# A change to a kernel

A Trainium2 kernel in Tile for eight cores. Each change is traced through the code before it is run; then its result is given, and at the end why.

## The reference

~~~python
import numpy as np
import jax
import jax.numpy as jnp
def _softmax(x, axis=-1):
    return jax.nn.softmax(x, axis=axis)
def _gelu(x):
    return jax.nn.gelu(x, approximate=True)
def _silu(x):
    return jax.nn.silu(x)
def _sigmoid(x):
    return jax.nn.sigmoid(x)
def _layernorm(x, axis=-1, eps=1e-05):
    m = jnp.mean(x, axis=axis, keepdims=True)
    v = jnp.var(x, axis=axis, keepdims=True)
    return (x - m) / jnp.sqrt(v + eps)
def _scatter_add(tgt, idx, src, axis=0):
    return tgt.at[idx].add(src)
def _segment_sum(src, seg, n):
    return jax.ops.segment_sum(src, seg, n)
kernel_name = 'mk_adj_resnorm_d1_adj_r2_84101d'
def setup_float32(seed: int=0):
    np.random.seed(seed)
    _w = jnp.asarray
    def _rec_inputs():
        import jax
        import jax.numpy as jnp
        _gk = jax.random.key(0)
        x = -0.0005207 + 1.001 * jax.random.normal(jax.random.fold_in(_gk, 1), (4096, 128), jnp.float32)
        _a = jax.random.bernoulli(jax.random.fold_in(_gk, 2), 0.00195312, (4096, 4096))
        _a = jnp.logical_or(_a, jnp.swapaxes(_a, -1, -2))
        _a = jnp.logical_or(_a, jnp.eye(4096, dtype=bool))
        _af = _a.astype(jnp.float32)
        _af = _af * jax.random.uniform(jax.random.fold_in(_gk, 3), (4096, 4096), jnp.float32, 0.05, 5.41998)
        adj = _af
        return (x, adj)
    x, adj = _rec_inputs()
    def _L0_gnn_setup():
        import jax, jax.numpy as jnp
        import numpy as np
        N = 4096
        C = 128
        key = jax.random.key(0)
        k1, k2, k3 = jax.random.split(key, 3)
        x = jax.random.normal(k1, (N, C), dtype=jnp.float32)
        evals = jax.random.uniform(k2, (N,), dtype=jnp.float32)
        evecs = jax.random.normal(k3, (N, N), dtype=jnp.float32)
        t = jnp.ones((1,), dtype=jnp.float32)
        return {'x': x, 'evals': evals, 'evecs': evecs, 't': t}
    _L0_gnn_all = _L0_gnn_setup()
    _L0_gnn_in = {k: v for k, v in _L0_gnn_all.items() if k in ('evals', 't')}
    del _L0_gnn_all
    return {'x': x, 'adj': adj, 'L0_gnn_evals': _L0_gnn_in['evals'], 'L0_gnn_t': _L0_gnn_in['t']}
def reference_float32(x, adj, L0_gnn_evals, L0_gnn_t):
    import jax
    import jax.numpy as jnp
    def _L0_gnn_ref(x, evals, evecs, t):
        import jax, jax.numpy as jnp
        import numpy as np
        N = 4096
        C = 128
        t_eff = jnp.clip(t[0], 1e-08, None)
        x_spec = jnp.einsum('nk,nc->kc', evecs, x)
        coefs = jnp.exp(-evals * t_eff)[:, None]
        out = jnp.einsum('nk,kc->nc', evecs, coefs * x_spec)
        return out
    x = _layernorm(x + _L0_gnn_ref(x, L0_gnn_evals, adj, L0_gnn_t), axis=-1)
    return x
_drawn_inputs = setup_float32
def setup_float32(seed=0):
    import zlib
    import numpy as np
    out = dict(_drawn_inputs(seed))
    spreads = {}
    factors = {}
    for name, (base, spread) in spreads.items():
        noise = np.random.default_rng([zlib.crc32(name.encode()), seed]).standard_normal(out[name].shape)
        drawn = base * np.exp(spread * noise) if base else spread * noise
        out[name] = jnp.asarray(drawn.astype(out[name].dtype))
    for name, factor in factors.items():
        out[name] = (out[name] * factor).astype(out[name].dtype)
    return out
def setup_inputs():
    return {k: jnp.asarray(v).astype(jnp.bfloat16) for k, v in setup_float32(0).items()}
def reference(**inputs):
    out = reference_float32(**{k: v.astype(jnp.float32) for k, v in inputs.items()})
    return jax.tree.map(lambda v: v.astype(jnp.bfloat16), out)
~~~

## The kernel

This version passes the check below.

~~~python
from concourse import mybir, bass
from concourse import masks
from concourse.kernels.custom_comms.mesh import tile_mesh_alltoall_device, tile_mesh_allgather_device
FP32 = mybir.dt.float32
BF16 = mybir.dt.bfloat16
ACT = mybir.ActivationFunctionType
ALU = mybir.AluOpType
AX = ("core_a", "core_b", "hbm")
def input_shard_spec():
    return {"adj": (None, AX), "L0_gnn_evals": (AX,)}
def kernel(tc, ins, outs):
    nc = tc.nc
    x, adj, ev, t = ins["x"], ins["adj"], ins["L0_gnn_evals"], ins["L0_gnn_t"]
    out = outs[0]
    GROUPS = [list(range(8))]
    NJ = 32
    with (
        tc.tile_pool(name="big", bufs=1) as big,
        tc.tile_pool(name="ps_t", bufs=3, space=bass.MemoryType.PSUM) as ps_t,
        tc.tile_pool(name="ps_x", bufs=1, space=bass.MemoryType.PSUM) as ps_x,
        tc.tile_pool(name="ps_o", bufs=3, space=bass.MemoryType.PSUM) as ps_o,
    ):
        xv = x.rearrange("(p j) c -> p j c", p=128)
        av = adj.rearrange("(p j) k -> p j k", p=128)
        pid = nc.sync.partition_id()
        tb = big.tile([4, 1], BF16, name="tb")
        evs = big.tile([4, 128], BF16, name="evs")
        nc.scalar.dma_start(out=evs[:], in_=ev.rearrange("(q k) -> q k", q=4))
        nc.scalar.dma_start(out=tb[:], in_=t[:].unsqueeze(0).broadcast_to([4, 1]))
        x_sb = []
        a_sb = []
        G = 4
        for g in range(NJ // G):
            xt = big.tile([128, G, 128], BF16, name=f"x{g}")
            at = big.tile([128, G, 512], BF16, name=f"a{g}")
            nc.sync.dma_start(out=xt[:], in_=xv[:, g * G:(g + 1) * G, :])
            nc.sync.dma_start(out=at[:], in_=av[:, g * G:(g + 1) * G, :])
            x_sb.append(xt)
            a_sb.append(at)
        ident = big.tile([128, 128], BF16, name="ident")
        masks.make_identity(nc, ident[:])
        identf = big.tile([4, 4], FP32, name="identf")
        nc.vector.tensor_copy(identf[:], ident[0:4, 0:4])
        tf = big.tile([4, 1], FP32, name="tf")
        nc.vector.tensor_scalar(out=tf[:], in0=tb[:], scalar1=1e-8, scalar2=None, op0=ALU.max)
        et = big.tile([4, 128], FP32, name="et")
        nc.vector.tensor_scalar(out=et[:], in0=evs[:], scalar1=tf[:], scalar2=None, op0=ALU.mult)
        ex = big.tile([4, 128], FP32, name="ex")
        nc.scalar.activation(out=ex[:], in_=et[:], func=ACT.Exp, scale=-1.0)
        eps = big.tile([128, 1], FP32, name="eps")
        nc.vector.memset(eps[:], 1e-5)
        dummy = big.tile([4, 128], FP32, name="dummy")
        nc.scalar.activation(out=dummy[:], in_=ex[:], func=ACT.Sqrt)
        xs_ps = ps_x.tile([128, 4, 128], FP32, name="xs_ps")
        cps = ps_x.tile([128, 4], FP32, name="cps")
        nc.tensor.matmul(cps[:], lhsT=ex[:], rhs=identf[:], start=True, stop=True)
        coef = big.tile([128, 4], FP32, name="coef")
        nc.vector.tensor_copy(coef[:], cps[:])
        aT = [big.tile([128, 2, 4, 128], BF16, name=f"aT{h}") for h in range(NJ // 2)]
        for j in range(NJ):
            at, xt, jj = a_sb[j // G], x_sb[j // G], j % G
            if j % 2 == 0:
                tp = ps_t.tile([128, 2, 4, 128], BF16, name="tp")
            for q in range(4):
                lhsT = at[:, jj, q * 128:(q + 1) * 128]
                nc.tensor.matmul(xs_ps[:, q, :], lhsT=lhsT, rhs=xt[:, jj, :],
                                 start=(j == 0 and q == 0), stop=(j == NJ - 1), skip_group_check=True)
                nc.tensor.transpose(tp[:, j % 2, q, :], lhsT, ident[:])
            if j % 2 == 1:
                h = j // 2
                if h % 2 == 0:
                    nc.vector.tensor_copy(aT[h][:], tp[:])
                else:
                    nc.scalar.copy(aT[h][:], tp[:])
        y = big.tile([128, 4, 128], BF16, name="y")
        for q in range(4):
            nc.vector.tensor_scalar(out=y[:, q, :], in0=xs_ps[:, q, :], scalar1=coef[:, q:q + 1], scalar2=None, op0=ALU.mult)
        part = big.tile([128, 8, 512], BF16, name="part")
        for r in range(8):
            op = ps_o.tile([128, 4, 128], FP32, name="op")
            for jj in range(4):
                j = r * 4 + jj
                for q in range(4):
                    nc.tensor.matmul(op[:, jj, :], lhsT=aT[j // 2][:, j % 2, q, :], rhs=y[:, q, :], start=(q == 0), stop=(q == 3))
            src = op[:].rearrange("p a b -> p (a b)")
            if r % 2 == 0:
                nc.vector.tensor_copy(part[:, r, :], src)
            else:
                nc.scalar.copy(part[:, r, :], src)
        recv = big.tile([128, 8, 512], BF16, name="recv")
        tile_mesh_alltoall_device(tc, recv[:], part[:], replica_groups=GROUPS)
        xr = big.tile([128, 4, 128], BF16, name="xr")
        nc.sync.dma_start(out=xr[:], in_=xv[:, bass.ds(pid * 4, 4), :])
        acc = ps_o.tile([128, 4, 128], FP32, name="op")
        af = acc[:].rearrange("p a b -> p (a b)")
        nc.tensor.matmul(af, lhsT=ident[:], rhs=xr[:].rearrange("p a b -> p (a b)"), start=True, stop=False)
        for r in range(8):
            nc.tensor.matmul(af, lhsT=ident[:], rhs=recv[:, r, :], start=False, stop=(r == 7))
        st = big.tile([128, 4, 6], FP32, name="st")
        mv = big.tile([128, 4, 2], FP32, name="mv")
        rs = big.tile([128, 4], FP32, name="rs")
        res = big.tile([128, 512], BF16, name="res")
        for jj in range(4):
            nc.vector.bn_stats(st[:, jj, :], acc[:, jj, :])
            nc.vector.bn_aggr(mv[:, jj, :], st[:, jj, :])
        nc.scalar.activation(out=rs[:], in_=mv[:, :, 1], func=ACT.Sqrt, bias=eps[:])
        nc.vector.reciprocal(rs[:], rs[:])
        for jj in range(4):
            nc.vector.tensor_scalar(out=res[:, jj * 128:(jj + 1) * 128], in0=acc[:, jj, :], scalar1=mv[:, jj, 0:1], scalar2=rs[:, jj:jj + 1],
                                    op0=ALU.subtract, op1=ALU.mult)
        every = big.tile([128, 8, 512], BF16, name="every")
        tile_mesh_allgather_device(tc, every[:], res[:], "R p f -> S p R f", replica_groups=GROUPS)
        nc.sync.dma_start(out=out.rearrange("(p f) c -> p (f c)", p=128), in_=every[:].rearrange("p a b -> p (a b)"))
~~~

## The check

Each version is built for the chip and then run in the instruction-level simulator with its race detector on. The run must end, and the outputs must be finite and agree with the reference within bounds. A version can fail by a data race, a semaphore race, a deadlock, NaN or inf, wrong values, a read of memory that it has not written, or a refusal by the build. The simulator fills memory that was never written with NaN and refuses most reads of bytes that still belong to an earlier tile. Tile gives a tile its slot at its first write; tiles of one tag take their slots in the order in which the code first writes them, while other ready work may be reordered; a deadlock over slots is found when the kernel is built. The race detector takes semaphore waits and drains, with what follows from them, as order. Queue order serves between TensorE's matmuls and transposes, except in the row-tile case below; on another engine it does not order a compute instruction's write after an earlier compute instruction's read, whatever the distance. It also counts as data races, when nothing orders them, two engines on one PSUM bank and 32-partition quadrant, reads included; two matmuls from different row tiles of one tiling mode into one bank and quadrant; and two Pool instructions in which different Q7 cores both read or both write the same 16 partitions, the cores being counted from each operand's start partition. A wait on an engine's compute instruction covers its earlier compute instructions. Most reads of SBUF or PSUM bytes last written under another tensor's name are refused, padding included.

## Change 1, to the kernel above

~~~diff
--- before.py
+++ after.py
@@ -1,113 +1,207 @@
 from concourse import mybir, bass
 from concourse import masks
-from concourse.kernels.custom_comms.mesh import tile_mesh_alltoall_device, tile_mesh_allgather_device
+from concourse.libnrt import PhysicalAddress, get_dma_mask_from_physical, logical_to_physical_core_id
 FP32 = mybir.dt.float32
 BF16 = mybir.dt.bfloat16
 ACT = mybir.ActivationFunctionType
 ALU = mybir.AluOpType
-AX = ("core_a", "core_b", "hbm")
+ET = mybir.EngineType
 def input_shard_spec():
-    return {"adj": (None, AX), "L0_gnn_evals": (AX,)}
+    return {
+        "x": ("core_a", None),
+        "adj": ("core_a", ("core_b", "hbm")),
+        "L0_gnn_evals": (("core_b", "hbm"),),
+    }
+def peer(arm, rank):
+    lg = arm.logical - arm.logical % 8 + rank
+    phys = logical_to_physical_core_id(lg, arm.node_id_4, trn_type="TRN2")
+    return PhysicalAddress.from_phys(phys), get_dma_mask_from_physical(arm.pa.phys, phys)
+def engines_of(mask, lo, n):
+    found = [e for e in range(16) if mask >> e & 1][lo:lo + n]
+    assert len(found) == n
+    return sum(1 << e for e in found)
 def kernel(tc, ins, outs):
     nc = tc.nc
     x, adj, ev, t = ins["x"], ins["adj"], ins["L0_gnn_evals"], ins["L0_gnn_t"]
     out = outs[0]
-    GROUPS = [list(range(8))]
-    NJ = 32
+    PSUM = bass.MemoryType.PSUM
     with (
         tc.tile_pool(name="big", bufs=1) as big,
-        tc.tile_pool(name="ps_t", bufs=3, space=bass.MemoryType.PSUM) as ps_t,
-        tc.tile_pool(name="ps_x", bufs=1, space=bass.MemoryType.PSUM) as ps_x,
-        tc.tile_pool(name="ps_o", bufs=3, space=bass.MemoryType.PSUM) as ps_o,
+        tc.tile_pool(name="ps_x", bufs=2, space=PSUM) as ps_x,
+        tc.tile_pool(name="ps_y", bufs=1, space=PSUM) as ps_y,
+        tc.tile_pool(name="ps_o", bufs=1, space=PSUM) as ps_o,
     ):
         xv = x.rearrange("(p j) c -> p j c", p=128)
         av = adj.rearrange("(p j) k -> p j k", p=128)
         pid = nc.sync.partition_id()
         tb = big.tile([4, 1], BF16, name="tb")
-        evs = big.tile([4, 128], BF16, name="evs")
-        nc.scalar.dma_start(out=evs[:], in_=ev.rearrange("(q k) -> q k", q=4))
-        nc.scalar.dma_start(out=tb[:], in_=t[:].unsqueeze(0).broadcast_to([4, 1]))
-        x_sb = []
-        a_sb = []
-        G = 4
-        for g in range(NJ // G):
-            xt = big.tile([128, G, 128], BF16, name=f"x{g}")
-            at = big.tile([128, G, 512], BF16, name=f"a{g}")
-            nc.sync.dma_start(out=xt[:], in_=xv[:, g * G:(g + 1) * G, :])
-            nc.sync.dma_start(out=at[:], in_=av[:, g * G:(g + 1) * G, :])
-            x_sb.append(xt)
-            a_sb.append(at)
+        evs = big.tile([4, 256], BF16, name="evs")
+        x_sb, a_sb = [], [[None] * 4 for _ in range(4)]
+        for g in range(4):
+            for jx in range(4):
+                at = big.tile([128, 4, 256], BF16, name=f"a{g}_{jx}")
+                nc.sync.dma_start(out=at[:], in_=av[:, jx * 4:(jx + 1) * 4, g * 256:(g + 1) * 256])
+                a_sb[g][jx] = at
+                if g == 0:
+                    xt = big.tile([128, 4, 128], BF16, name=f"x{jx}")
+                    nc.sync.dma_start(out=xt[:], in_=xv[:, jx * 4:(jx + 1) * 4, :])
+                    x_sb.append(xt)
+                if g == 0 and jx == 1:
+                    nc.scalar.dma_start(out=evs[:], in_=ev.rearrange("(g k) -> g k", g=4))
+                    nc.scalar.dma_start(out=tb[:], in_=t[:].unsqueeze(0).broadcast_to([4, 1]))
+        xr = big.tile([128, 512], BF16, name="xr")
+        xrv = x.rearrange("(a m j) c -> m a (j c)", a=4, m=128)
+        nc.sync.dma_start(out=xr[:], in_=xrv[:, bass.ds(pid % 4, 1), :].squeeze(1))
         ident = big.tile([128, 128], BF16, name="ident")
         masks.make_identity(nc, ident[:])
+        sel = big.tile([128, 4, 32], BF16, name="sel")
+        nc.gpsimd.memset(sel[:], 0.0)
+        for b in range(4):
+            nc.gpsimd.affine_select(out=sel[:], in_=sel[:], compare_op=ALU.not_equal, fill=1.0,
+                                    base=-32 * b, pattern=[[0, 4], [-1, 32]], channel_multiplier=1)
+        selv = sel[:].rearrange("p a b -> p (a b)")
         identf = big.tile([4, 4], FP32, name="identf")
-        nc.vector.tensor_copy(identf[:], ident[0:4, 0:4])
-        tf = big.tile([4, 1], FP32, name="tf")
-        nc.vector.tensor_scalar(out=tf[:], in0=tb[:], scalar1=1e-8, scalar2=None, op0=ALU.max)
-        et = big.tile([4, 128], FP32, name="et")
-        nc.vector.tensor_scalar(out=et[:], in0=evs[:], scalar1=tf[:], scalar2=None, op0=ALU.mult)
-        ex = big.tile([4, 128], FP32, name="ex")
-        nc.scalar.activation(out=ex[:], in_=et[:], func=ACT.Exp, scale=-1.0)
-        eps = big.tile([128, 1], FP32, name="eps")
-        nc.vector.memset(eps[:], 1e-5)
-        dummy = big.tile([4, 128], FP32, name="dummy")
-        nc.scalar.activation(out=dummy[:], in_=ex[:], func=ACT.Sqrt)
-        xs_ps = ps_x.tile([128, 4, 128], FP32, name="xs_ps")
-        cps = ps_x.tile([128, 4], FP32, name="cps")
-        nc.tensor.matmul(cps[:], lhsT=ex[:], rhs=identf[:], start=True, stop=True)
-        coef = big.tile([128, 4], FP32, name="coef")
-        nc.vector.tensor_copy(coef[:], cps[:])
-        aT = [big.tile([128, 2, 4, 128], BF16, name=f"aT{h}") for h in range(NJ // 2)]
-        for j in range(NJ):
-            at, xt, jj = a_sb[j // G], x_sb[j // G], j % G
-            if j % 2 == 0:
-                tp = ps_t.tile([128, 2, 4, 128], BF16, name="tp")
-            for q in range(4):
-                lhsT = at[:, jj, q * 128:(q + 1) * 128]
-                nc.tensor.matmul(xs_ps[:, q, :], lhsT=lhsT, rhs=xt[:, jj, :],
-                                 start=(j == 0 and q == 0), stop=(j == NJ - 1), skip_group_check=True)
-                nc.tensor.transpose(tp[:, j % 2, q, :], lhsT, ident[:])
-            if j % 2 == 1:
-                h = j // 2
-                if h % 2 == 0:
-                    nc.vector.tensor_copy(aT[h][:], tp[:])
+        nc.gpsimd.tensor_copy(identf[:], ident[0:4, 0:4])
+        mine = [big.tile([128, 2, 128], BF16, name=f"mine{g}") for g in range(4)]
+        theirs = [big.tile([128, 2, 128], BF16, name=f"theirs{g}") for g in range(4)]
+        yrep = [[big.tile([128, 2, 2, 128], BF16, name=f"yrep{g}_{b}") for b in range(2)] for g in range(4)]
+        T = [big.tile([128, 4, 4, 32, 4], FP32, name=f"T{g}") for g in range(4)]
+        part = big.tile([128, 4, 512], BF16, name="part")
+        recv = big.tile([128, 4, 512], BF16, name="recv")
+        every = big.tile([128, 8, 512], BF16, name="every")
+        res = big.tile([128, 512], BF16, name="res")
+        coef = big.tile([128, 2, 4], FP32, name="coef")
+        o_ps = [ps_o.tile([128, 4, 128], FP32, name=f"o{a}") for a in range(4)]
+        xs_ps = [None] * 4
+        with (
+            tc.manual_schedule(engines={ET.PE, ET.DVE, ET.Activation}),
+            tc.collective(replica_groups=[list(range(8))], shared_outs=[*(th[:] for th in theirs), recv[:], every[:]], sems=6) as cc,
+        ):
+            zero = big.tile([128, 512], BF16, name="zero")
+            nc.vector.memset(zero[:], 0.0)
+            eps = big.tile([128, 1], FP32, name="eps")
+            nc.vector.memset(eps[:], 1e-5)
+            def warm(n):
+                wp = ps_y.tile([128, 512], FP32, name="yA")
+                for _ in range(n):
+                    nc.tensor.matmul(wp[:], lhsT=zero[:, 0:128], rhs=zero[:], start=True, stop=True)
+            def s1(g, jx):
+                if jx == 0:
+                    xs_ps[g] = ps_x.tile([128, 2, 128], FP32, name="xs")
+                for J in range(4):
+                    for e in range(2):
+                        nc.tensor.matmul(xs_ps[g][:, e, :], lhsT=a_sb[g][jx][:, J, e::2], rhs=x_sb[jx][:, J, :],
+                                         start=(jx == 0 and J == 0 and e == 0), stop=(jx == 3 and J == 3), skip_group_check=True)
+                src = a_sb[g][jx][:].rearrange("p j k -> p (j k)").bitcast(FP32).rearrange("p (j q i) -> p j q i", j=4, q=4)
+                nc.vector.transpose(T[g][:, :, :, :, jx], src)
+            def exchange(g):
+                nc.scalar.activation(out=mine[g][:, 0, :], in_=xs_ps[g][:, 0, :], func=ACT.Copy, scale=coef[:, 0, g:g + 1])
+                nc.scalar.activation(out=mine[g][:, 1, :], in_=xs_ps[g][:, 1, :], func=ACT.Copy, scale=coef[:, 1, g:g + 1])
+                for arm in tc.SwitchCoreId([ET.Pool], n=256):
+                    pa, mask = peer(arm, arm.logical % 8 ^ 4)
+                    cc.remote_dma(theirs[g][:], mine[g][:], remote_sem=cc.sems[g], pid=pa.pnc, routing_id=pa.rid,
+                                  dma_engine_mask=engines_of(mask, 0, 8))
+                cc.wait_inc(cc.sems[g], 8, acquire=[theirs[g][:]])
+            def replicate(g):
+                y = [ps_y.tile([128, 2, 2, 128], FP32, name=n) for n in ("yA", "yB")]
+                for k, src in enumerate((mine[g], theirs[g])):
+                    for qq in range(4):
+                        rows = slice(32 * qq, 32 * qq + 32)
+                        nc.tensor.matmul(y[qq % 2][:, qq // 2, :, :].rearrange("p e c -> p (e c)"), lhsT=selv[rows, :],
+                                         rhs=src[rows, :, :].rearrange("p e c -> p (e c)"),
+                                         start=(k == 0 and qq < 2), stop=(k == 1), tile_position=(32 * qq, 0), skip_group_check=True)
+                nc.vector.tensor_copy(yrep[g][0][:], y[0][:])
+                nc.scalar.copy(yrep[g][1][:], y[1][:])
+            def s2(g, J):
+                for qq in range(4):
+                    for e in range(2):
+                        for a in range(4):
+                            rows = slice(32 * a, 32 * a + 32)
+                            w = T[g][rows, J, qq, :, :].rearrange("p m n -> p (m n)").bitcast(BF16)
+                            nc.tensor.matmul(o_ps[a][:, J, :], lhsT=w[:, e::2], rhs=yrep[g][qq % 2][rows, qq // 2, e, :],
+                                             start=(g == 0 and J == 0 and qq == 0 and e == 0), stop=(g == 3 and qq == 3 and e == 1),
+                                             tile_position=(32 * a, 0), skip_group_check=True)
+            warm(8)
+            s1(0, 0)
+            s1(0, 1)
+            tf = big.tile([4, 1], FP32, name="tf")
+            nc.vector.tensor_scalar(out=tf[:], in0=tb[:], scalar1=1e-8, scalar2=None, op0=ALU.max)
+            et = big.tile([4, 256], FP32, name="et")
+            nc.vector.tensor_scalar(out=et[:], in0=evs[:], scalar1=tf[:], scalar2=None, op0=ALU.mult)
+            ex = big.tile([4, 256], FP32, name="ex")
+            nc.scalar.activation(out=ex[:], in_=et[:], func=ACT.Exp, scale=-1.0)
+            cps = ps_y.tile([128, 2, 4], FP32, name="yB")
+            for e in range(2):
+                nc.tensor.matmul(cps[:, e, :], lhsT=ex[:, e::2], rhs=identf[:], start=True, stop=True)
+            nc.vector.tensor_copy(coef[:], cps[:])
+            dummy = big.tile([4, 256], FP32, name="dummy")
+            nc.scalar.activation(out=dummy[:], in_=ex[:], func=ACT.Sqrt)
+            s1(0, 2)
+            s1(0, 3)
+            exchange(0)
+            for jx in range(3):
+                s1(1, jx)
+            replicate(0)
+            s1(1, 3)
+            exchange(1)
+            for jx in range(4):
+                s1(2, jx)
+                s2(0, jx)
+                if jx == 2:
+                    replicate(1)
+            exchange(2)
+            for jx in range(4):
+                s1(3, jx)
+                s2(1, jx)
+                if jx == 2:
+                    replicate(2)
+            exchange(3)
+            for J in range(4):
+                s2(2, J)
+            replicate(3)
+            for J in range(4):
+                s2(3, J)
+            for a in range(4):
+                src, dst = o_ps[a][:].rearrange("p j c -> p (j c)"), part[:, a, :]
+                if a % 2 == 0:
+                    nc.vector.tensor_copy(dst, src)
                 else:
-                    nc.scalar.copy(aT[h][:], tp[:])
-        y = big.tile([128, 4, 128], BF16, name="y")
-        for q in range(4):
-            nc.vector.tensor_scalar(out=y[:, q, :], in0=xs_ps[:, q, :], scalar1=coef[:, q:q + 1], scalar2=None, op0=ALU.mult)
-        part = big.tile([128, 8, 512], BF16, name="part")
-        for r in range(8):
-            op = ps_o.tile([128, 4, 128], FP32, name="op")
-            for jj in range(4):
-                j = r * 4 + jj
-                for q in range(4):
-                    nc.tensor.matmul(op[:, jj, :], lhsT=aT[j // 2][:, j % 2, q, :], rhs=y[:, q, :], start=(q == 0), stop=(q == 3))
-            src = op[:].rearrange("p a b -> p (a b)")
-            if r % 2 == 0:
-                nc.vector.tensor_copy(part[:, r, :], src)
-            else:
-                nc.scalar.copy(part[:, r, :], src)
-        recv = big.tile([128, 8, 512], BF16, name="recv")
-        tile_mesh_alltoall_device(tc, recv[:], part[:], replica_groups=GROUPS)
-        xr = big.tile([128, 4, 128], BF16, name="xr")
-        nc.sync.dma_start(out=xr[:], in_=xv[:, bass.ds(pid * 4, 4), :])
-        acc = ps_o.tile([128, 4, 128], FP32, name="op")
-        af = acc[:].rearrange("p a b -> p (a b)")
-        nc.tensor.matmul(af, lhsT=ident[:], rhs=xr[:].rearrange("p a b -> p (a b)"), start=True, stop=False)
-        for r in range(8):
-            nc.tensor.matmul(af, lhsT=ident[:], rhs=recv[:, r, :], start=False, stop=(r == 7))
-        st = big.tile([128, 4, 6], FP32, name="st")
-        mv = big.tile([128, 4, 2], FP32, name="mv")
-        rs = big.tile([128, 4], FP32, name="rs")
-        res = big.tile([128, 512], BF16, name="res")
-        for jj in range(4):
-            nc.vector.bn_stats(st[:, jj, :], acc[:, jj, :])
-            nc.vector.bn_aggr(mv[:, jj, :], st[:, jj, :])
-        nc.scalar.activation(out=rs[:], in_=mv[:, :, 1], func=ACT.Sqrt, bias=eps[:])
-        nc.vector.reciprocal(rs[:], rs[:])
-        for jj in range(4):
-            nc.vector.tensor_scalar(out=res[:, jj * 128:(jj + 1) * 128], in0=acc[:, jj, :], scalar1=mv[:, jj, 0:1], scalar2=rs[:, jj:jj + 1],
-                                    op0=ALU.subtract, op1=ALU.mult)
-        every = big.tile([128, 8, 512], BF16, name="every")
-        tile_mesh_allgather_device(tc, every[:], res[:], "R p f -> S p R f", replica_groups=GROUPS)
-        nc.sync.dma_start(out=out.rearrange("(p f) c -> p (f c)", p=128), in_=every[:].rearrange("p a b -> p (a b)"))
+                    nc.scalar.copy(dst, src)
+            for arm in tc.SwitchCoreId([ET.Pool], n=256):
+                me = arm.logical % 8
+                sends = []
+                for a in range(4):
+                    pa, mask = peer(arm, me - me % 4 + a)
+                    sends.append(bass.RemoteDMATransfer(
+                        dma_engine_mask=engines_of(mask, 4 * a, 4), srcs=[part[:, a, :]],
+                        dsts=[bass.Dst(recv[:, me % 4, :], rid=pa.rid, pnc=pa.pnc, write_sem=cc.sems[4].sem)]))
+                cc.remote_dma_fused(sends)
+            cc.wait_inc(cc.sems[4], 16, acquire=[recv[:]])
+            acc = ps_x.tile([128, 4, 128], FP32, name="xs")
+            af = acc[:].rearrange("p j c -> p (j c)")
+            nc.tensor.matmul(af, lhsT=ident[:], rhs=xr[:], start=True, stop=False)
+            for s in range(4):
+                nc.tensor.matmul(af, lhsT=ident[:], rhs=recv[:, s, :], start=False, stop=(s == 3))
+            st = big.tile([128, 4, 6], FP32, name="st")
+            mv = big.tile([128, 4, 2], FP32, name="mv")
+            rs = big.tile([128, 4], FP32, name="rs")
+            for J in range(4):
+                nc.vector.bn_stats(st[:, J, :], acc[:, J, :])
+                nc.vector.bn_aggr(mv[:, J, :], st[:, J, :])
+            nc.scalar.activation(out=rs[:], in_=mv[:, :, 1], func=ACT.Sqrt, bias=eps[:])
+            nc.vector.reciprocal(rs[:], rs[:])
+            for J in range(4):
+                nc.vector.tensor_scalar(out=res[:, J * 128:(J + 1) * 128], in0=acc[:, J, :], scalar1=mv[:, J, 0:1],
+                                        scalar2=rs[:, J:J + 1], op0=ALU.subtract, op1=ALU.mult)
+            ov = out.rearrange("(r m j) c -> m r (j c)", r=8, m=128)
+            for arm in tc.SwitchCoreId([ET.Pool, ET.SP], n=256):
+                me = arm.logical % 8
+                if me == 0:
+                    cc.wait_inc(cc.sems[5], 3 * 16 + 4 * 8, acquire=[every[:]])
+                    nc.sync.dma_start(out=ov[:, 0, :], in_=res[:])
+                    nc.sync.dma_start(out=ov[:, 1:8, :], in_=every[:, 1:8, :])
+                else:
+                    pa, mask = peer(arm, 0)
+                    n = 16 if me < 4 else 8
+                    cc.remote_dma(every[:, me, :], res[:], remote_sem=cc.sems[5], pid=pa.pnc, routing_id=pa.rid,
+                                  dma_engine_mask=engines_of(mask, 0, n))
~~~

### Trace

1. The diff, in order.
- Imports: mesh helpers go; `PhysicalAddress`, `get_dma_mask_from_physical` and `logical_to_physical_core_id` arrive.
- `input_shard_spec`: x is split over core_a, adj over both axes, evals over the other two.
- `peer` and `engines_of` pick a remote core and a set of DMA engines.
- Pools: `ps_t` goes; `ps_x` has bufs=2, `ps_y` and `ps_o` bufs=1.
- Loads: sixteen `a{g}_{jx}` [128,4,256], four x tiles, `xr` by `pid % 4`.
- `sel`, made by Pool `affine_select`; `identf` by a Pool copy.
- Buffers `mine`, `theirs`, `yrep`, `T`, `part`, `recv`, `every`, `res`, `coef`, and `o0..o3`.
- A manual schedule and a collective with six semaphores.
- `warm`, `s1`, `exchange`, `replicate`, `s2` and their calls.
- Partial exchange, sum, normalization, and a gather on core 0.

2. PSUM space. Tag `xs` takes 2 banks; its largest tile is [128,4,128] fp32 = 2 KiB, one bank. `yA` and `yB` take 2, `o0..o3` take 4. That totals 8 banks of 8. The warm tile and the replicate tiles share tag `yA`; `cps` shares `yB`. The fit is exact.

3. Layout through `s1` and `s2`. A local x row is p*16 + 4*jx + J. The 32x32 fp32 transpose puts column pair 32q+i on partition 32a+i, with m = p - 32a along the free dimension, into `T[g][:, J, q, m, jx]`. The (m n) flattening gives output partition 4m+jx, so the row is 512a + 4*(4m+jx) + J. The view `xrv`, "(a m j)" with j=4, gives the same row. For g=0, column 2*(32q+i)+e is selected by `w[:, e::2]`, and `a_sb[g][jx][:, J, e::2]` gives the same split in `xs`. Indices agree at first, middle and last trips.

4. The coefficients. `ex` is [4,256]; `lhsT=ex[:, e::2]` is 4 by 128, and `identf` places row g in column g, so `cps[p,e,g]` is ex[g, 2p+e]. `exchange` scales by `coef[:, e, g:g+1]`. The matching core holds the same evals, so the sum of `mine` and `theirs` is scaled alike.

5. Starts in `s1` and `s2`. Only j=0, e=0 starts `xs`; the Trainium skill's PSUM page says a start clears the whole bank's bits on the written quadrants, so e=1 overwrites at first. `o_ps[a]` starts once at g=0, J=0, qq=0, e=0; columns for J=1..3 find clear bits. Those sums are kept.

6. Row tiles in `s2`. Are different row tiles sent to one bank? Rows `32 * a` go to `o_ps[a]` with `tile_position=(32 * a, 0)`. Each a has its own tag and bank. Row tile 0 writes only `o0`, row tile 96 only `o3`. This place separates them.

7. Row tiles in `replicate`. The write is `y[qq % 2][:, qq // 2, :, :]` with `lhsT=selv[rows, :]`, `rows = slice(32 * qq, 32 * qq + 32)` and `tile_position=(32 * qq, 0)`. By hand for k=0:
- qq=0: row tile 0, bank `yA`, bytes 0-1023.
- qq=1: row tile 32, bank `yB`, bytes 0-1023.
- qq=2: row tile 64, bank `yA`, bytes 1024-2047.
- qq=3: row tile 96, bank `yB`, bytes 1024-2047.

The output has 128 columns of weights, hence all four quadrants. So row tiles 0 and 64 both write `yA`, and 32 and 96 both write `yB`. For k=1 the same pairs recur, and qq=0 of k=1 follows qq=2 of k=0.

8. Is anything between qq=0 and qq=2? Only the qq=1 matmul, on a third row tile, writing `yB`. No wait, drain or other engine's result stands between them: all four k=0 operands come from `mine[g]` and `selv`, ready together. Disjoint columns do not help, since the conflict is by bank and quadrant. The Trainium skill's PSUM page says that two TensorE writes from different row tiles of one mode into one bank and quadrant raise a collision, and that software must synchronise them. In-order starts do not close it, because different row tiles run concurrently, a few ns apart. Nor does Tile: between two TensorE instructions only queue order is kept, and that does not serve across row tiles. All four use 32-row tiles with 128 columns, so the mode is the same. The question stays open to the failure, in every call, first in `replicate(0)`.

9. Exchange counts. Each pairwise send uses 8 engines, and `cc.wait_inc(cc.sems[g], 8, ...)` expects 8. The fused send has four engines to each of four destinations; each core receives from four senders, 16, as waited. At core 0, three peers send 16 and four send 8: 80 = `3 * 16 + 4 * 8`. Each phase has its own semaphore.

10. Slots under the manual order. The third `xs` (g=2) needs xs 0's release by `exchange(0)`'s two activations, issued before. `replicate(1)` reuses `yA`/`yB` after the copies of `replicate(0)`; those copies wait on PE only. The `replicate(3)` matmuls depend on `exchange(3)`, which precedes them. No cycle shows in the printed lines.

11. Other operands. The Pool writes `sel` and `identf` in SBUF only. `every[:, 1:8, :]` is filled by the seven senders; slot 0 is not read. The bodies of the collective helpers are left out, so their internals are not judged.

12. Weighing. The arithmetic, counts and bank total hold. The one certain fault is the shared banks of `replicate`: row tiles 0 and 64 in `yA`, 32 and 96 in `yB`, unordered on every schedule. The forecast is that the race detector reports a PSUM conflict between two TensorE matmuls in `replicate(0)`.

Verdict before the run: it fails with a data race (chance of passing: 8 in 100).

### Result

The version failed with a data race.

~~~text
concourse.bass_interp.WorkerRaceCondition: Worker process crashed during simulation: 1 (exit code 1), 2 (exit code 1), 3 (exit code 1), 4 (exit code 1), 5 (exit code 1), 6 (exit code 1), 7 (exit code 1), 8 (exit code 1)
Worker 1 raised bass_rust.PsumBankConflict: PSUM bank conflict (core 0): PE WRITE(yA_559) and the earlier PE WRITE(yA_559) both use PSUM bank 2, partitions 0-31, and nothing orders them: the earlier instruction is PE instruction #132 and engine PE is only synchronized with PE instructions through #82. PSUM collision: two Tensor Engine matmuls from different row tiles (stationary operands at SBUF partitions 0 and 64, tiling mode 32x128) write the same PSUM bank quadrant (partitions 0-127 and 0-127) without ordering. The PE array runs different row tiles of one tiling mode concurrently; on trn2  [cut]
Prior Instruction I-561 :  PE Matmult wait:S[Activation_88]>=4 out=[dt.float32@yA_559_set:[[512, 128], [1, 256]]] in=[dt.bfloat16@mine0_175_set:[[256, 32], [1, 256]], dt.bfloat16@sel_159_set:[[128, 32], [1, 128]]] start_tensor_calc=True stop_tensor_calc=False tile_size=(32, 128) tile_position=(0, 0) ldweights=False  layer=timed_kernel
Current Instruction I-563 :  PE Matmult out=[dt.float32@yA_559_set+256:[[512, 128], [1, 256]]] in=[dt.bfloat16@mine0_175_set+16384:[[256, 32], [1, 256]], dt.bfloat16@sel_159_set+8192:[[128, 32], [1, 128]]] start_tensor_calc=False stop_tensor_calc=False tile_size=(32, 128) tile_position=(64, 0) ldweights=False  layer=timed_kernel
Prior Instruction Traceback:
File "kernel.py", line 144, in kernel
replicate(0)
File "kernel.py", line 110, in replicate
nc.tensor.matmul(y[qq % 2][:, qq // 2, :, :].rearrange("p e c -> p (e c)"), lhsT=selv[rows, :],
~~~

## Trying a fix

Step 7 found this fault. The message's `yA_559`, row tiles 0 and 64 and tile size (32, 128) are its qq=0 and qq=2 in `replicate(0)`. A repair must supply one row tile per bank; all eight banks are taken, so zero-masked 128-row selectors do it, for `yB` as well.

~~~diff
--- before.py
+++ after.py
@@ -55,10 +55,10 @@
         ident = big.tile([128, 128], BF16, name="ident")
         masks.make_identity(nc, ident[:])
-        sel = big.tile([128, 4, 32], BF16, name="sel")
+        sel = big.tile([128, 4, 4, 32], BF16, name="sel")
         nc.gpsimd.memset(sel[:], 0.0)
         for b in range(4):
-            nc.gpsimd.affine_select(out=sel[:], in_=sel[:], compare_op=ALU.not_equal, fill=1.0,
+            nc.gpsimd.affine_select(out=sel[:, b, :, :], in_=sel[:, b, :, :], compare_op=ALU.not_equal, fill=1.0,
                                     base=-32 * b, pattern=[[0, 4], [-1, 32]], channel_multiplier=1)
-        selv = sel[:].rearrange("p a b -> p (a b)")
+        selv = sel[:].rearrange("p q a b -> p q (a b)")
         identf = big.tile([4, 4], FP32, name="identf")
         nc.gpsimd.tensor_copy(identf[:], ident[0:4, 0:4])
@@ -107,8 +107,7 @@
                 for k, src in enumerate((mine[g], theirs[g])):
                     for qq in range(4):
-                        rows = slice(32 * qq, 32 * qq + 32)
-                        nc.tensor.matmul(y[qq % 2][:, qq // 2, :, :].rearrange("p e c -> p (e c)"), lhsT=selv[rows, :],
-                                         rhs=src[rows, :, :].rearrange("p e c -> p (e c)"),
-                                         start=(k == 0 and qq < 2), stop=(k == 1), tile_position=(32 * qq, 0), skip_group_check=True)
+                        nc.tensor.matmul(y[qq % 2][:, qq // 2, :, :].rearrange("p e c -> p (e c)"), lhsT=selv[:, qq, :],
+                                         rhs=src[:].rearrange("p e c -> p (e c)"),
+                                         start=(k == 0 and qq < 2), stop=(k == 1), skip_group_check=True)
                 nc.vector.tensor_copy(yrep[g][0][:], y[0][:])
                 nc.scalar.copy(yrep[g][1][:], y[1][:])
~~~

Each selector has ones only where p = 32*qq + i, so a 128-row matmul gives the same product, and every write of `yA` and `yB` comes from the full array, where queue order serves. The starts and the bank total are unchanged; `sel` grows from 256 to 1024 bytes a partition. The main risk is a later fault that the first one hid, in the exchanges or in the gather on core 0. Chance of passing: 80 in 100.

The patched version passed the check.

The run confirms that the masked 128-row selectors cure the fault and leave the exchanges and the gather on core 0 intact; the patched version was not run on a chip. `yB` was mended in the same patch and not tested alone. "every write of `yA` and `yB` comes from the full array" is false: `cps` writes tag `yB` from the 4 rows of `ex`, and the copy into `coef` comes before `replicate` reuses the slot. "A repair must supply one row tile per bank" is too strict: a wait that orders the matmuls of the two row tiles would also do. The patch gives up the overlap of the four row tiles in `replicate`.

## Why change 1 failed

The rule is the one in the message and on the Trainium skill's PSUM page: two row tiles of one tiling mode may not write one bank and quadrant without ordering. Before the change no matmul had a `tile_position`, and all but the 4-row one into `cps`, which had its own tile, contracted over 128 rows, so queue order served. The fault is real on a chip too: that page measured error 1004 at four or more fp32 columns per matmul, and here there are 256.

The trace in hindsight. Steps 7 and 8 decided it, by listing the bank of each row tile and by finding nothing but queue order between the writes.

The counts that held: 8 banks; 3*16 + 4*8 = 80; four senders of four engines give 16; a pairwise send gives 8; 1024 bytes per 256 fp32 columns.

Step 9 matched announced counts, and step 11 left the helpers' bodies aside; the patched version passed with both unchanged. As in step 6, `o_ps[a]` with `tile_position=(32 * a, 0)` stays in the patched version, so that use of row tiles is accepted. The pair in `yB` of step 7 (row tiles 32 and 96) has the same form; no run showed it alone.

To carry over. When matmuls are given different `tile_position` rows, list the PSUM bank each writes: two row tiles of one mode in one bank and quadrant need an ordering, or else separate banks or quadrants, even at disjoint columns.
